# A change to a kernel

A Trainium2 kernel in raw Bass. Each change is traced through the code before it is run; then its result is given, and at the end why.

## The inputs

From the reference program:

~~~python
kernel_name = 'mk_perceiver_d1_seqx_r2_40a6de'
~~~

The reference program's inputs, by name, type and shape:

~~~text
x: float32 [4, 128, 512]
ctx_1024: float32 [4, 2048, 512]
L0_xattn_Wq: float32 [512, 512]
L0_xattn_bq: float32 [512]
L0_xattn_Wk: float32 [512, 512]
L0_xattn_bk: float32 [512]
L0_xattn_Wv: float32 [512, 512]
L0_xattn_bv: float32 [512]
L0_xattn_Wo: float32 [512, 512]
L0_xattn_bo: float32 [512]
L0_attn_Wq: float32 [512, 512]
L0_attn_Wk: float32 [512, 512]
L0_attn_Wv: float32 [512, 512]
L0_attn_Eq: float32 [129, 32]
L0_attn_Ek: float32 [129, 32]
L0_attn_Ev: float32 [129, 32]
L0_ffn_Wq: float32 [512, 512]
L0_ffn_bq: float32 [512]
L0_ffn_Wk: float32 [512, 512]
L0_ffn_bk: float32 [512]
L0_ffn_Wv: float32 [512, 512]
L0_ffn_bv: float32 [512]
L0_ffn_Wp: float32 [512, 512]
L0_ffn_bp: float32 [512]
L0_ffn_Wr: float32 [15, 512]
L0_ffn_br: float32 [15]
L0_ffn_Ws: float32 [2, 512]
L0_ffn_bs: float32 [2]
L0_ffn_temperature: float32 [16, 1, 1]
L0_ffn_query_embedding: float32 [16, 1, 32]
~~~

## The kernel

This version passes the check below. Parts that the changes do not touch are left out, as marked.

~~~python
from contextlib import ExitStack
import concourse.bass as bass
import numpy as np
from concourse import mybir
F32 = mybir.dt.float32
F32R = mybir.dt.float32r
BF16 = mybir.dt.bfloat16
ACT = mybir.ActivationFunctionType
ALU = mybir.AluOpType
AX = mybir.AxisListType
P = 128
B = 4
D = 512
C = D // P
H = 16
HD = D // H
J = P // HD
G = B * C
SK = 2048
T = SK // P
# ... lines 21 to 23 left out
SCALE = float(HD) ** -0.5
def program(nc, a, out):
    with ExitStack() as ctx:
        def sb(name, shape, dt=F32):
            return ctx.enter_context(nc.sbuf_tensor(name, shape, dt))
# ... lines 29 to 31 left out
        blocks = sb("blocks", [P, G, J, P])
        s_buf = sb("s_buf", [P, 2, B * H, P])
        raw = sb("raw", [P, C, D])
        x_hi = sb("x_hi", [P, C, D], F32R)
        x_lo = sb("x_lo", [P, C, D], F32R)
        w_hi = sb("w_hi", [P, 2, C, D], F32R)
        w_lo = sb("w_lo", [P, 2, C, D], F32R)
# ... lines 39 to 51 stand in the diff
        ek_parts = sb("ek_parts", [3 * HD, 3, 2 * P], BF16)
# ... lines 53 to 58 stand in the diff
        temp = sb("temp", [P, H])
        soft = sb("soft", [P, 3, H])
        rmax = sb("rmax", [P, B * H])
        rsum = sb("rsum", [P, B * H])
        rinv = sb("rinv", [P, B * H])
        w_gate = sb("w_gate", [P, C, NG])
# ... lines 65 to 68 left out
        ps = ctx.enter_context(nc.psum_tensor("ps", [P, 8, 512], F32))
# ... lines 70 to 73 left out
        y_ln0, y_ln = v_buf[:, 1], v_buf[:, 0]
# ... lines 75 to 80 left out
        k_parts = as_bf16(s_buf[:, 0, 32:56, :], 3 * 2048).rearrange("p (r c n) -> p r c n", r=3, c=C)
        q_pack = as_bf16(s_buf[:, 0, 0:32, :], 8192)
        k_pack = extra[:, :].bitcast(BF16)
        probs_t = s_buf[:, 1].rearrange("p (g j) q -> p g j q", j=J)
# ... lines 85 to 103 stand in the diff
        def schedule(eng, first, stage, last):
            first()
            stage(0, 0)
            with eng.Fori(0, (T - 4) // 2) as i:
# ... lines 108 to 170 left out
        def _(pe):
            mm = nc.tensor.matmul
            PARTS = ((0, 0), (0, 1), (1, 0))
            x_parts, w_parts = (x_hi, x_lo), (w_hi, w_lo)
            def transposes(y, banks, k):
                for c in range(C):
                    for b in range(B):
                        if c == 0:
                            pe.wait_ge(s["ln_done"], B * k + b + 1)
                        last = nc.tensor.transpose(ps[:, banks + c, b * P:(b + 1) * P], y[:, b, c * P:(c + 1) * P], ident[:])
                    last.then_inc(s["tr_done"], 1)
            def proj_t(slot, bank, done, hg):
                for n, (u, v) in enumerate(PARTS):
                    for c in range(C):
                        last = mm(ps[:, bank, :], w_parts[v][:, slot, c, hg * P:(hg + 1) * P], x_parts[u][:, c, :],
                                  start=n + c == 0, stop=n == 2 and c == C - 1)
                last.then_inc(done, 1)
            def proj_n(slot, bank, done, b):
                for n, (u, v) in enumerate(PARTS):
                    for c in range(C):
                        last = mm(ps[:, bank, :], x_parts[u][:, c, b * P:(b + 1) * P], w_parts[v][:, slot, c, :],
                                  start=n + c == 0, stop=n == 2 and c == C - 1)
                last.then_inc(done, 1)
# ... lines 194 to 200 left out
                pe.wait_ge(s["wsplit_lo"], n + 1)
            def project(t):
                pe.wait_ge(s["ctx_lo"], C * t + C)
# ... lines 204 to 209 stand in the diff
                        proj_n(1, n % 2, s["kv_psum"], n - 4)
            def score(t):
                for g in range(G):
                    b, hg = divmod(g, C)
# ... lines 214 to 219 left out
            def attend(t, p, first=False, final=False):
                for b in range(B):
# ... lines 222 to 226 left out
                    for hg in range(C):
                        for j in range(J):
                            h = hg * J + j
                            last = mm(ps[j * HD:(j + 1) * HD, 4 + b, hg * P:(hg + 1) * P],
                                      v_buf[:, p, b, h * HD:(h + 1) * HD], s_buf[:, p, b * H + h, :],
# ... lines 232 to 238 stand in the diff
                pe.wait_ge(s["wq_in"], 16)
                pe.wait_ge(s["x_hi_done"], C)
                for hg in range(C):
                    for c in range(C):
# ... lines 243 to 249 stand in the diff
                score(t + 1)
                attend(t, p, first=isinstance(t, int) and t == 0)
            def last():
                attend(T - 1, 1, final=True)
# ... lines 254 to 271 left out
            def relative(parts, pack, psum_done, drained):
                for n in range(16):
                    drained(n)
                    for i in range(8):
                        r = 8 * n + i
                        rows = pack[0:3 * HD, :].rearrange("p (n q) -> p n q", q=P)[:, :, r]
# ... lines 278 to 281 left out
            def rk_free(n):
# ... lines 283 to 286 left out
                else:
                    pe.wait_ge(s["rk_evac"], n - 7)
            def rq_free(n):
                if n < 8:
                    pe.wait_ge(s["rk_evac"], 8 + n + 1)
                else:
                    pe.wait_ge(s["rq_evac"], n - 7)
            pe.wait_ge(s["tab_l"], 2)
            pe.wait_ge(s["qpack_in"], 16 * 12)
            relative(ek_parts, q_pack, s["rk_psum"], rk_free)
# ... lines 297 to 332 stand in the diff
            pe.wait_ge(s["ev_in"], 16)
# ... lines 334 to 400 stand in the diff
                last.then_inc(s["g_psum"], 1)
            weight_ready(7)
            for b in range(B):
                pe.wait_ge(s["ot3_lo"], b + 1)
                out_proj(1, b, s["y_psum"], b)
        @block.scalar
        def _(act):
            copy = nc.scalar.copy
# ... lines 409 to 411 left out
            def weight_hi(n):
                act.wait_ge(s["wraw_in"], 16 * (n + 1))
                act.wait_ge(s[WEIGHTS[n][1]], WEIGHTS[n][2])
                copy(w_hi[:, n % 2], raw[:]).then_inc(s["wsplit_hi"], 1)
# ... lines 416 to 421 left out
            def kv_copy(t, p, n):
                act.wait_ge(s["kv_psum"], 8 * t + n + 1)
                if n < 4:
                    if not (isinstance(t, int) and t == 0):
                        act.wait_ge(s["s_psum"], 16 * t)
                    nc.scalar.activation(k_t[:, n, :], ps[:, n % 2, :], ACT.Identity,
                                         bias=cols[:, 1, n:n + 1]).then_inc(s["kv_evac"], 1)
# ... lines 429 to 440 left out
            def exp(t, p, b):
                act.wait_ge(s["sub_done"], 4 * t + b + 1)
                part = s_buf[:, p, b * H:(b + 1) * H, :]
                nc.scalar.activation(part, part, ACT.Exp).then_inc(s["exp_done"], 1)
            def first():
# ... lines 446 to 450 left out
                copy(w_hi[:, 1], wv_raw).then_inc(s["wkv_hi"], 1)
                ln_std(0)
                act.wait_ge(s["cols_in"], 16)
                act.wait_ge(s["tab_l"], 2)
                for n in range(8):
                    kv_copy(0, 0, n)
# ... lines 457 to 462 stand in the diff
                    kv_copy(t + 1, 1 - p, n)
                    if n in (1, 2, 3, 4):
                        exp(t, p, n - 1)
                if isinstance(t, int) and t == 0:
# ... lines 467 to 473 left out
            def split_hi(c, bank):
                copy(x_hi[:, c, :], ps[:, bank, :]).then_inc(s["x_hi_done"], 1)
# ... lines 476 to 503 left out
            for hg in range(C):
                act.wait_ge(s["kr"], hg + 1)
                copy(k_parts[:, 1, hg, :], kf[:, hg, :]).then_inc(s["km"], 1)
            weight_hi(4)
            for b in range(B):
                act.wait_ge(s["v2_psum"], b + 1)
                copy(v_buf[:, 1, b, :], ps[:, b, :]).then_inc(s["v2_evac"], 1)
            weight_hi(5)
            for n in range(16):
# ... lines 513 to 552 stand in the diff
        def _(pool):
            pool.memset(ident[:], 0.0).then_inc(s["ident_done"], 1)
            pool.wait_ge(s["ident_done"], 1)
            pool.affine_select(out=ident[:], in_=ident[:], compare_op=ALU.not_equal, fill=1.0, base=0,
                               pattern=[[-1, P]], channel_multiplier=1).then_inc(s["ident_done"], 1)
# ... lines 558 to 572 left out
            pool.tensor_tensor(x_res[:], x_res[:], bo, ALU.add).then_inc(s["xb_done"], 1)
            pool.wait_ge(s["bv_in"], 16)
            def v_bias(t, p):
                for b in range(B):
                    pool.wait_ge(s["kv_evac"], 8 * t + 4 + b + 1)
                    pool.tensor_tensor(v_buf[:, p, b, :], v_buf[:, p, b, :], bv_all, ALU.add).then_inc(s["v_ready"], 1)
            def ctx_split(t):
                for c in range(C):
                    pool.wait_ge(s["ctx_hi"], C * t + c + 1)
                    pool.tensor_tensor(x_lo[:, c, :], raw[:, c, :], x_hi[:, c, :], ALU.subtract).then_inc(s["ctx_lo"], 1)
# ... lines 583 to 600 stand in the diff
                r = r_all[:, :].rearrange("p (o q) -> p o q", o=1).broadcast_to([P, H, P])
                pool.tensor_tensor(part, part, r, ALU.mult).then_inc(s["attn_pool"], 1)
            def first():
# ... lines 604 to 637 stand in the diff
            def layer_norm(k, ready):
                for b in range(B):
                    ready(b)
                    nc.vector.bn_stats(stats[:, b, :], x_res[:, b, :]).then_inc(s["stats_done"], 1)
                for b in range(B):
                    dve.wait_ge(s["stats_done"], B * k + b + 1)
                    nc.vector.bn_aggr(mean_var[:, b, :], stats[:, b, :]).then_inc(s["mv_done"], 1)
                dve.wait_ge(s["mv_done"], B * (k + 1))
                nc.vector.tensor_scalar(rstd[:], mean_var[:, :, 1], EPS, None, ALU.add).then_inc(s["var_done"], 1)
                dve.wait_ge(s["std_done"], k + 1)
                nc.vector.reciprocal(rstd[:], rstd[:]).then_inc(s["rstd_done"], 1)
                dve.wait_ge(s["rstd_done"], k + 1)
                for b in range(B):
                    y = y_ln0 if k == 0 else y_ln
                    nc.vector.tensor_scalar(y[:, b, :], x_res[:, b, :], mean_var[:, b, 0:1], rstd[:, b:b + 1],
                                            ALU.subtract, ALU.mult).then_inc(s["ln_done"], 1)
            dve.wait_ge(s["wkv_hi"], 1)
            tt(w_lo[:, 0], wk_raw, w_hi[:, 0], ALU.subtract).then_inc(s["wkv_lo"], 1)
            for c in range(C):
                dve.wait_ge(s["ctx_hi"], c + 1)
                tt(x_lo[:, c, :], raw[:, c, :], x_hi[:, c, :], ALU.subtract).then_inc(s["ctx_lo"], 1)
            dve.wait_ge(s["wkv_hi"], 2)
            tt(w_lo[:, 1], wv_raw, w_hi[:, 1], ALU.subtract).then_inc(s["wkv_lo"], 1)
            dve.wait_ge(s["x_in"], 16)
# ... lines 662 to 670 stand in the diff
                                            cols[rows, 0, hg:hg + 1], SCALE, ALU.add, ALU.mult).then_inc(s["q_evac"], 1)
            dve.wait_ge(s["rel_in"], 32)
            tt(eq_rel, eq_rel, ek_rel, ALU.mult).then_inc(s["pos_mul"], 1)
            dve.wait_ge(s["pos_mul"], 1)
            nc.vector.tensor_reduce(pos[:], eq_rel, AX.X, ALU.add).then_inc(s["pos_done"], 1)
            dve.wait_ge(s["small_in"], 48)
            nc.vector.scalar_tensor_tensor(soft[:, 0], temp[:], -1.0, temp[:], ALU.mult, ALU.min).then_inc(s["soft_a"], 1)
            def over_heads(t):
                return t[:, :].rearrange("p (o q) -> p o q", o=1).broadcast_to([P, H, P])
            def maxima(t, p):
                for b in range(B):
                    dve.wait_ge(s["s_evac"], 16 * t + 4 * b + 4)
                    nc.vector.tensor_reduce(m_part[:, b, :], s_buf[:, p, b * H:(b + 1) * H, :].rearrange("p h q -> p q h"),
                                            AX.X, ALU.max).then_inc(s["max_done"], 1)
                dve.wait_ge(s["max_done"], 4 * t + 4)
                nc.vector.tensor_reduce(m_all[:], m_part[:, :, :].rearrange("p b q -> p q b"), AX.X,
                                        ALU.max).then_inc(s["m_ready"], 1)
            def softmax(t, p):
                dve.wait_ge(s["m_ready"], t + 1)
# ... lines 690 to 708 stand in the diff
                    tt(part, part, over_heads(r_all), ALU.mult).then_inc(s["attn_dve"], 1)
            def first():
                maxima(0, 0)
# ... lines 712 to 714 left out
            def last():
                softmax(T - 1, 1)
            schedule(dve, first, stage, last)
            def split_lo(c, bank, n):
                dve.wait_ge(s["x_hi_done"], C * n + c + 1)
                tt(x_lo[:, c, :], ps[:, bank, :], x_hi[:, c, :], ALU.subtract).then_inc(s["x_lo_done"], 1)
# ... lines 721 to 730 stand in the diff
                split_lo(c, 4 + c, 2)
            for hg in range(C):
                dve.wait_ge(s["qh"], hg + 1)
                tt(q_rest[:, hg, :], k_t[:, hg, :], q_parts[:, 0, hg, :], ALU.subtract).then_inc(s["qr"], 1)
            for hg in range(C):
                dve.wait_ge(s["qm"], hg + 1)
                tt(q_parts[:, 2, hg, :], q_rest[:, hg, :], q_parts[:, 1, hg, :], ALU.subtract).then_inc(s["ql"], 1)
            kf = v_buf[:, 0]
            for hg in range(C):
                dve.wait_ge(s["kf_evac"], hg + 1)
                for j in range(J):
                    rows = slice(j * HD, (j + 1) * HD)
# ... lines 743 to 752 left out
            for n in range(16):
                dve.wait_ge(s["rq_psum"], n + 1)
                pm = pos[:, 8 * n:8 * n + 8].rearrange("p (m o) -> p m o", o=1).broadcast_to([P, 8, B * H])
                tt(s_buf[:, 0, :, 8 * n:8 * n + 8].rearrange("p n m -> p m n"),
                   ps[:, n % 8, :].rearrange("p (m n) -> p m n", m=8), pm, ALU.add).then_inc(s["rq_evac"], 1)
            dve.wait_ge(s["rq_evac"], 16)
            def keys(t, b):
                return t[:, b * H:(b + 1) * H].rearrange("p (h o) -> p h o", o=1).broadcast_to([P, H, P])
            lg4 = s_buf[:, 0].rearrange("p (j c b) q -> p j c b q", j=J, c=C)
            for b in range(B):
                for hg in range(C):
# ... lines 764 to 787 stand in the diff
                    dst = out_t[j * HD:(j + 1) * HD, :, :, i]
                    tt(dst, ev_part[i * HD:(i + 1) * HD, :, :, j], dst, ALU.add).then_inc(s["ot2_done"], 1)
            dve.wait_ge(s["rinv2"], 1)
            for b in range(B):
# ... lines 792 to 836 stand in the diff
                part = ps[:, bank:bank + 4, :].rearrange("p a n -> p (a n)").rearrange("p (h m) -> p h m", m=P)
# ... lines 838 to 857 stand in the diff
            for b in range(B):
                dve.wait_ge(s["g_psum"], b + 1)
                tt(gate[:, b, :], ps[:, 4 + b, 0:NG], b_gate[:], ALU.add).then_inc(s["g_bias"], 1)
            dve.wait_ge(s["g_bias"], B)
            routed, shared = gate[:, :, 0:NR], gate[:, :, NR:NG]
            nc.vector.tensor_reduce(gtmp[:, :, 0], routed, AX.X, ALU.max).then_inc(s["g_max"], 1)
            nc.vector.tensor_reduce(gtmp[:, :, 1], shared, AX.X, ALU.max).then_inc(s["g_max"], 1)
            dve.wait_ge(s["g_max"], 2)
            tt(routed, routed, gtmp[:, :, 0:1].broadcast_to([P, B, NR]), ALU.subtract).then_inc(s["g_sub"], 1)
# ... lines 867 to 929 left out
~~~

## The check

Each version is built for the chip and then run in the instruction-level simulator with its race detector on. The run must end, and the outputs must be finite and agree with the reference within bounds. A version can fail by a data race, a semaphore race, a deadlock, NaN or inf, wrong values, a read of memory that it has not written, or a refusal by the build. The simulator fills memory that was never written with NaN and refuses most reads of bytes that still belong to an earlier tile.

## Change 1, to the kernel above

~~~diff
--- before.py
+++ after.py
@@ -39,13 +39,14 @@
         k_t = sb("k_t", [P, C, D])
         v_buf = sb("v_buf", [P, 2, B, D])
         extra = sb("extra", [P, 4096])
-        pool_tmp = extra[:, 0:2048]
+        pool_tmp = extra[:, 0:1024]
         bv_all = extra[:, 2048:2560]
         bo_all = extra[:, 2560:3072]
         m_part = extra[:, 3072:3584].rearrange("p (b q) -> p b q", b=B)
-        z_part = extra[:, 3584:3968].rearrange("p (n q) -> p n q", n=3)
+        z_part = extra[:, 1024:1536].rearrange("p (n q) -> p n q", n=4)
         ev_rel = extra[:, :].rearrange("p (l d) -> p l d", d=HD)
         bias3 = extra[:, 0:2048].rearrange("p (n e) -> p n e", n=4)
+        z_all = extra[:, 1536:1664]
         ident = sb("ident", [P, P])
         m_all = sb("m_all", [P, P])
         r_all = sb("r_all", [P, P])
@@ -53,6 +54,7 @@
         eq_parts = sb("eq_parts", [3 * HD, 3, 2 * P], BF16)
         pos = sb("pos", [P, P])
         cols = sb("cols", [P, 3, C])
+        bq_scaled = sb("bq_scaled", [P, C])
         stats = sb("stats", [P, B, 6])
         mean_var = sb("mean_var", [P, B, 2])
         rstd = sb("rstd", [P, B])
@@ -85,19 +87,19 @@
         lg = s_buf[:, 0].rearrange("p (n b) q -> p n b q", b=B)
         names = """x_in wq_in wk_in wv_in cols_in bv_in bo_in tab_in ctx_in ctx_hi ctx_lo wkv_hi wkv_lo wraw_in wsplit_hi wsplit_lo
             tab_h tab_r tab_m tab_l x_hi_done x_lo_done rel_in small_in
-            ident_done qzero stats_done mv_done var_done std_done rstd_done ln_done tr_done tr_evac q_psum q_evac xb_done
+            ident_done qzero stats_done mv_done var_done std_done rstd_done ln_done tr_done tr_evac q_psum q_evac q_evac_act bq_done xb_done
             pos_mul pos_done
             kv_psum kv_evac v_ready s_psum s_evac max_done m_ready sub_done exp_done
             sum_dve zadd zmore zpool z_done r_ready attn_dve attn_pool av_done
             ot_evac wo_psum x1_done
             ev_in qpack_in kpack_in qh qr qm ql kf_evac kh kr km kl
             q2_psum q2_evac q2_blocks k2_psum k2_blocks v2_psum v2_evac
-            rk_psum rk_evac rq_psum rq_evac lg_psum lg_done max2 sub2_dve sub2_pool exp2 sum2 rinv2
-            at_psum at_act at_dve av2 ev2 ot2_evac ot2_done back_psum back_mul x2_done
+            rk_psum rk_evac rq_psum rq_evac lg_psum lg_done max2 sub2 exp2 sum2 rinv2
+            at_psum at_done av2 ev2 ot2_evac ot2_done back_psum back_mul x2_done
             soft_a soft_b soft_c soft_d soft_e
             b3_in xp_done
-            q3_psum q3_bias q3_sq q3_ss q3_rt q3_rn q3_a q3_b q3_done q3t_psum q3t_evac k3_psum k3_blocks v3_psum v3_done
-            lg3_psum max3 sub3 exp3 sum3 rinv3 nrm3_dve nrm3_pool at3_psum at3_act at3_dve av3 ot3_evac ot3_hi ot3_lo
+            q3_psum q3_bias q3_sq q3_ss q3_rt q3_rn q3_rsp qe_done q3_a q3_done q3t_psum q3t_evac k3_psum k3_blocks k3_blocks_act v3_psum v3_done
+            lg3_psum max3 sub3 exp3 sum3 rinv3 rexp3 rb_psum ot3_done at3_psum at3_done av3 ot3_evac ot3_hi ot3_lo
             g_psum g_bias g_max g_sub g_exp g_top g_c1 g_c2 g_c3 g_c4 g_c5 g_c6 y_psum fin_done out_done""".split()
         s = {n: sem(n) for n in names}
         block = ctx.enter_context(nc.Block())
@@ -204,6 +206,8 @@
                 for n in range(8):
                     if n >= 2 or not (isinstance(t, int) and t == 0):
                         pe.wait_ge(s["kv_evac"], 8 * t + n - 1)
+                    if isinstance(t, int) and t == 0 and n % 4 == 0:
+                        pe.wait_ge(s["wkv_lo"], 1 + n // 4)
                     if n < 4:
                         proj_t(0, n % 2, s["kv_psum"], n)
                     else:
@@ -232,7 +236,6 @@
                                       start=first and hg == 0, stop=final and hg == C - 1, skip_group_check=True)
                     last.then_inc(s["av_done"], 1)
             def first():
-                pe.wait_ge(s["wkv_lo"], 2)
                 project(0)
                 pe.wait_ge(s["ident_done"], 2)
                 transposes(y_ln0, 4, 0)
@@ -243,7 +246,8 @@
                         last = mm(ps[:, 4 + hg, :], wq_raw[:, c, hg * P:(hg + 1) * P], x_t0[:, c, :],
                                   start=c == 0, stop=c == C - 1)
                     last.then_inc(s["q_psum"], 1)
-                pe.wait_ge(s["q_evac"], 16)
+                pe.wait_ge(s["q_evac"], 8)
+                pe.wait_ge(s["q_evac_act"], 8)
                 score(0)
             def stage(t, p):
                 project(t + 1)
@@ -297,36 +301,40 @@
             pe.wait_ge(s["kpack_in"], 16 * 12)
             relative(eq_parts, k_pack, s["rq_psum"], rq_free)
             pe.wait_ge(s["k2_blocks"], 16)
+            def logits(b):
+                for hg in range(C):
+                    g = b * C + hg
+                    if g < 4:
+                        pe.wait_ge(s["rq_evac"], 8 + g + 1)
+                    else:
+                        pe.wait_ge(s["lg_done"], g - 3)
+                    for j in range(J):
+                        mm(ps[:, hg, j * P:(j + 1) * P], s_buf[:, 1, (j * C + hg) * B + b, :], ident[:],
+                           start=j == 0, stop=False, is_transpose=True, skip_group_check=True)
+                    mm(ps[:, hg, :], k_t[:, hg, b * P:(b + 1) * P], blocks[:, g].rearrange("p j m -> p (j m)"),
+                       start=False, stop=True, skip_group_check=True).then_inc(s["lg_psum"], 1)
+            def attention_t(b):
+                pe.wait_ge(s["exp2"], b + 1)
+                for hg in range(C):
+                    g = b * C + hg
+                    if g < 4:
+                        pe.wait_ge(s["rq_evac"], 12 + g + 1)
+                    else:
+                        pe.wait_ge(s["at_done"], g - 3)
+                    for j in range(J):
+                        last = nc.tensor.transpose(ps[:, 4 + hg, j * P:(j + 1) * P], lg[:, j * C + hg, b, :], ident[:])
+                    last.then_inc(s["at_psum"], 1)
+            for b in range(B):
+                logits(b)
+            for b in range(B):
+                attention_t(b)
+            pe.wait_ge(s["lg_done"], G)
             for g in range(G):
                 b, hg = divmod(g, C)
-                if g < 8:
-                    pe.wait_ge(s["rq_evac"], 8 + g + 1)
-                else:
-                    pe.wait_ge(s["lg_done"], g - 7)
-                for j in range(J):
-                    mm(ps[:, g % 8, j * P:(j + 1) * P], s_buf[:, 1, (j * C + hg) * B + b, :], ident[:],
-                       start=j == 0, stop=False, is_transpose=True, skip_group_check=True)
-                mm(ps[:, g % 8, :], k_t[:, hg, b * P:(b + 1) * P], blocks[:, g].rearrange("p j m -> p (j m)"),
-                   start=False, stop=True, skip_group_check=True).then_inc(s["lg_psum"], 1)
-            for g in range(G):
-                if g < 4:
-                    pe.wait_ge(s["lg_done"], G)
-                else:
-                    pe.wait_ge(s["at_act"], (g - 4) // 2 + 1) if g % 2 == 0 else pe.wait_ge(s["at_dve"], (g - 4) // 2 + 1)
-                pe.wait_ge(s["exp2"], g // C + 1)
-                b, hg = divmod(g, C)
-                for j in range(J):
-                    last = nc.tensor.transpose(ps[:, g % 4, j * P:(j + 1) * P], lg[:, j * C + hg, b, :], ident[:])
-                last.then_inc(s["at_psum"], 1)
-            for g in range(G):
-                b, hg = divmod(g, C)
-                if g % 2 == 0:
-                    pe.wait_ge(s["at_act"], g // 2 + 1)
-                else:
-                    pe.wait_ge(s["at_dve"], g // 2 + 1)
+                pe.wait_ge(s["at_done"], g + 1)
                 for j in range(J):
                     h = hg * J + j
-                    last = mm(ps[j * HD:(j + 1) * HD, 4 + b, hg * P:(hg + 1) * P], v_buf[:, 1, b, h * HD:(h + 1) * HD],
+                    last = mm(ps[j * HD:(j + 1) * HD, b, hg * P:(hg + 1) * P], v_buf[:, 1, b, h * HD:(h + 1) * HD],
                               probs_t[:, g, j, :], start=hg == 0, stop=hg == C - 1, skip_group_check=True)
                 if hg == C - 1:
                     last.then_inc(s["av2"], 1)
@@ -334,67 +342,78 @@
             for bank in range(4):
                 for n in range(32):
                     l, i = bank * 32 + n, n % 4
-                    last = mm(ps[i * HD:(i + 1) * HD, bank, n // 4 * 64:(n // 4 + 1) * 64], ev_rel[:, l, :],
-                              probs_t[:, :, :, l].rearrange("p g j -> p (g j)"), start=n < 4, stop=n >= 28, skip_group_check=True)
+                    last = mm(ps[i * HD:(i + 1) * HD, 4 + bank, n // 4 * 64:(n // 4 + 1) * 64], ev_rel[:, l, :],
+                              probs_t[:, :, :, l].rearrange("p g j -> p (g j)"), start=n < 4, stop=n >= 28,
+                              skip_group_check=True)
                 last.then_inc(s["ev2"], 1)
-            for b in range(B):
-                pe.wait_ge(s["ot2_done"], 16)
-                for hg in range(C):
-                    last = nc.tensor.transpose(ps[:, 4 + b, hg * P:(hg + 1) * P], k_t[:, b, hg * P:(hg + 1) * P], ident[:])
+            pe.wait_ge(s["ot2_done"], 16)
+            for b in range(B):
+                for hg in range(C):
+                    last = nc.tensor.transpose(ps[:, b, hg * P:(hg + 1) * P], k_t[:, b, hg * P:(hg + 1) * P], ident[:])
                 last.then_inc(s["back_psum"], 1)
-            transposes(y_ln, 0, 2)
+            transposes(y_ln, 4, 2)
             pe.wait_ge(s["x_lo_done"], 3 * C)
             weight_ready(4)
             for b in range(B):
                 pe.wait_ge(s["back_mul"], b + 1)
-                proj_n(0, 4 + b, s["q3_psum"], b)
+                proj_n(0, b, s["q3_psum"], b)
             weight_ready(5)
             for hg in range(C):
-                proj_t(1, hg, s["k3_psum"], hg)
+                proj_t(1, 4 + hg, s["k3_psum"], hg)
             weight_ready(6)
             for b in range(B):
                 pe.wait_ge(s["q3_bias"], b + 1)
-                proj_n(0, 4 + b, s["v3_psum"], b)
-            for c in range(C):
-                pe.wait_ge(s["k3_blocks"], 4 * c + 4)
-                for b in range(B):
-                    pe.wait_ge(s["q3_done"], 1)
-                    last = nc.tensor.transpose(ps[:, c, b * P:(b + 1) * P], s_buf[:, 1, b * C + c, :], ident[:])
-                last.then_inc(s["q3t_psum"], 1)
-            pe.wait_ge(s["q3t_evac"], C)
-            for g in range(G):
-                b, hg = divmod(g, C)
-                if b == 1:
+                proj_n(0, b, s["v3_psum"], b)
+            pe.wait_ge(s["k3_blocks"], 8)
+            pe.wait_ge(s["k3_blocks_act"], 8)
+            for b in range(B):
+                pe.wait_ge(s["q3_done"], b + 1)
+                for c in range(C):
+                    last = nc.tensor.transpose(ps[:, 4 + c, b * P:(b + 1) * P], s_buf[:, 1, b * C + c, :], ident[:])
+            last.then_inc(s["q3t_psum"], 1)
+            def logits3(b):
+                bank = 4 * (b % 2)
+                if b == 0:
                     pe.wait_ge(s["v3_done"], B)
+                    pe.wait_ge(s["q3t_evac"], C)
                 if b >= 2:
                     pe.wait_ge(s["sub3"], b - 1)
-                mm(ps[:, 4 * (b % 2) + hg, :], s_buf[:, 1, 32 + 4 * hg + b, :],
-                   blocks[:, g].rearrange("p j m -> p (j m)"), start=True, stop=True).then_inc(s["lg3_psum"], 1)
-            for g in range(G):
-                if g < 4:
-                    pe.wait_ge(s["sub3"], B)
+                for hg in range(C):
+                    mm(ps[:, bank + hg, :], s_buf[:, 1, 32 + 4 * hg + b, :],
+                       blocks[:, b * C + hg].rearrange("p j m -> p (j m)"), start=True, stop=True).then_inc(s["lg3_psum"], 1)
+            def attention3_t(b):
+                pe.wait_ge(s["exp3"], b + 1)
+                if b < 2:
+                    pe.wait_ge(s["sub3"], b + 3)
                 else:
-                    pe.wait_ge(s["at3_act"] if g % 2 == 0 else s["at3_dve"], (g - 4) // 2 + 1)
-                if g // C < 2:
-                    pe.wait_ge(s["nrm3_dve"], g // C + 1)
-                else:
-                    pe.wait_ge(s["nrm3_pool"], g // C - 1)
-                for j in range(J):
-                    last = nc.tensor.transpose(ps[:, g % 4, j * P:(j + 1) * P], s_buf[:, 0, g * J + j, :], ident[:])
-                last.then_inc(s["at3_psum"], 1)
-            for g in range(G):
-                b, hg = divmod(g, C)
-                pe.wait_ge(s["at3_act"] if g % 2 == 0 else s["at3_dve"], g // 2 + 1)
-                for j in range(J):
-                    h = hg * J + j
-                    last = mm(ps[j * HD:(j + 1) * HD, 4 + b, hg * P:(hg + 1) * P], v_buf[:, 1, b, h * HD:(h + 1) * HD],
-                              probs_t[:, g, j, :], start=hg == 0, stop=hg == C - 1, skip_group_check=True)
-                if hg == C - 1:
-                    last.then_inc(s["av3"], 1)
+                    pe.wait_ge(s["at3_done"], C * (b - 1))
+                for hg in range(C):
+                    g = b * C + hg
+                    for j in range(J):
+                        last = nc.tensor.transpose(ps[:, 4 * (b % 2) + hg, j * P:(j + 1) * P], s_buf[:, 0, g * J + j, :],
+                                                   ident[:])
+                    last.then_inc(s["at3_psum"], 1)
+            for b in range(B):
+                logits3(b)
+            for b in range(B):
+                attention3_t(b)
+            for b in range(B):
+                pe.wait_ge(s["at3_done"], G)
+                for hg in range(C):
+                    for j in range(J):
+                        h = hg * J + j
+                        last = mm(ps[j * HD:(j + 1) * HD, b, hg * P:(hg + 1) * P], v_buf[:, 1, b, h * HD:(h + 1) * HD],
+                                  probs_t[:, b * C + hg, j, :], start=hg == 0, stop=hg == C - 1, skip_group_check=True)
+                last.then_inc(s["av3"], 1)
+            for b in range(B):
+                pe.wait_ge(s["rexp3"], b + 1)
+                for hg in range(C):
+                    last = nc.tensor.transpose(ps[:, 4 + b, hg * P:(hg + 1) * P], v_buf[:, 0, b, hg * P:(hg + 1) * P],
+                                               ident[:])
+                last.then_inc(s["rb_psum"], 1)
             pe.wait_ge(s["small_in"], 48)
             for b in range(B):
-                pe.wait_ge(s["ot3_evac"], b + 1)
-                pe.wait_ge(s["ot3_hi"], b + 1)
+                pe.wait_ge(s["ot3_done"], b + 1)
                 for hg in range(C):
                     last = mm(ps[:, 4 + b, 0:NG], k_t[:, b, hg * P:(hg + 1) * P], w_gate[:, hg, :],
                               start=hg == 0, stop=hg == C - 1)
@@ -457,6 +476,15 @@
                 for c in range(C):
                     act.wait_ge(s["tr_done"], c + 1)
                     copy(x_t0[:, c, :], ps[:, 4 + c, :]).then_inc(s["x_hi_done"], 1)
+                act.wait_ge(s["qzero"], 1)
+                act.wait_ge(s["bq_done"], 1)
+                for hg in range(C):
+                    act.wait_ge(s["q_psum"], hg + 1)
+                    for j in range(J // 2, J):
+                        rows = slice(j * HD, (j + 1) * HD)
+                        nc.scalar.activation(blocks[rows, hg::C, j, :], ps[rows, 4 + hg, :].rearrange("p (b q) -> p b q", b=B),
+                                             ACT.Identity, bias=bq_scaled[rows, hg:hg + 1],
+                                             scale=SCALE).then_inc(s["q_evac_act"], 1)
                 s_copy(0, 0)
             def stage(t, p):
                 for n in range(8):
@@ -513,40 +541,67 @@
                 act.wait_ge(s["rk_psum"], n + 1)
                 copy(s_buf[:, 1, :, 8 * n:8 * n + 8].rearrange("p n l -> p l n"),
                      ps[:, n % 8, :].rearrange("p (l n) -> p l n", l=8)).then_inc(s["rk_evac"], 1)
-            for b in range(B):
-                act.wait_ge(s["sub2_dve"] if b < 2 else s["sub2_pool"], b % 2 + 1)
+            def exp2(b):
+                act.wait_ge(s["sub2"], b + 1)
                 part = lg[:, :, b, :]
                 nc.scalar.activation(part, part, ACT.Exp, scale=SCALE).then_inc(s["exp2"], 1)
-            for g in range(0, G, 2):
-                act.wait_ge(s["at_psum"], g + 1)
-                copy(probs_t[:, g, :, :], ps[:, g % 4, :]).then_inc(s["at_act"], 1)
+            def at_copy(b):
+                for hg in range(C):
+                    act.wait_ge(s["at_psum"], C * b + hg + 1)
+                    copy(probs_t[:, C * b + hg, :, :], ps[:, 4 + hg, :]).then_inc(s["at_done"], 1)
+            exp2(0)
+            exp2(1)
+            exp2(2)
+            act.wait_ge(s["lg_psum"], G)
+            at_copy(0)
+            at_copy(1)
+            exp2(3)
+            at_copy(2)
+            at_copy(3)
             for b in range(B):
                 act.wait_ge(s["av2"], b + 1)
-                copy(k_t[:, b, :], ps[:, 4 + b, :]).then_inc(s["ot2_evac"], 1)
+                copy(k_t[:, b, :], ps[:, b, :]).then_inc(s["ot2_evac"], 1)
             ln_std(2)
             for c in range(C):
                 act.wait_ge(s["tr_done"], 2 * C + c + 1)
-                split_hi(c, c)
+                split_hi(c, 4 + c)
+            weight_hi(6)
             act.wait_ge(s["q3_bias"], B)
             nc.scalar.activation(s_buf[:, 1, 16:32, :], s_buf[:, 1, 0:16, :], ACT.Square).then_inc(s["q3_sq"], 1)
             act.wait_ge(s["q3_ss"], 1)
             nc.scalar.activation(rsum[:], rsum[:], ACT.Sqrt).then_inc(s["q3_rt"], 1)
-            weight_hi(6)
+            for hg in range(C):
+                act.wait_ge(s["k3_psum"], hg + 1)
+                for j in range(J // 2, J):
+                    rows = slice(j * HD, (j + 1) * HD)
+                    nc.scalar.activation(blocks[rows, hg::C, j, :], ps[rows, 4 + hg, :].rearrange("p (b q) -> p b q", b=B),
+                                         ACT.Identity, bias=cols[rows, 2, hg:hg + 1]).then_inc(s["k3_blocks_act"], 1)
             weight_hi(7)
+            act.wait_ge(s["q3t_psum"], 1)
             for c in range(C):
-                act.wait_ge(s["q3t_psum"], c + 1)
-                copy(s_buf[:, 1, 32 + 4 * c:36 + 4 * c, :], ps[:, c, :]).then_inc(s["q3t_evac"], 1)
-            for b in range(B):
+                copy(s_buf[:, 1, 32 + 4 * c:36 + 4 * c, :], ps[:, 4 + c, :]).then_inc(s["q3t_evac"], 1)
+            def exp3(b):
                 act.wait_ge(s["sub3"], b + 1)
                 part = s_buf[:, 0, b * H:(b + 1) * H, :]
                 nc.scalar.activation(part, part, ACT.Exp, scale=SCALE).then_inc(s["exp3"], 1)
-            for g in range(0, G, 2):
-                act.wait_ge(s["at3_psum"], g + 1)
-                copy(probs_t[:, g, :, :], ps[:, g % 4, :]).then_inc(s["at3_act"], 1)
+            def at3_copy(b):
+                for hg in range(C):
+                    act.wait_ge(s["at3_psum"], C * b + hg + 1)
+                    copy(probs_t[:, C * b + hg, :, :], ps[:, 4 * (b % 2) + hg, :]).then_inc(s["at3_done"], 1)
+            exp3(0)
+            exp3(1)
+            exp3(2)
+            act.wait_ge(s["lg3_psum"], G)
+            at3_copy(0)
+            exp3(3)
+            for b in range(1, B):
+                at3_copy(b)
             for b in range(B):
                 act.wait_ge(s["av3"], b + 1)
-                copy(k_t[:, b, :], ps[:, 4 + b, :]).then_inc(s["ot3_evac"], 1)
-                copy(x_hi[:, b, :], ps[:, 4 + b, :]).then_inc(s["ot3_hi"], 1)
+                copy(k_t[:, b, :], ps[:, b, :]).then_inc(s["ot3_evac"], 1)
+            for b in range(B):
+                act.wait_ge(s["ot3_done"], b + 1)
+                copy(x_hi[:, b, :], k_t[:, b, :]).then_inc(s["ot3_hi"], 1)
             act.wait_ge(s["g_sub"], 2)
             nc.scalar.activation(gate[:], gate[:], ACT.Exp).then_inc(s["g_exp"], 1)
         @block.gpsimd
@@ -583,18 +638,18 @@
             def weight_lo(n):
                 pool.wait_ge(s["wsplit_hi"], n + 1)
                 pool.tensor_tensor(w_lo[:, n % 2], raw[:], w_hi[:, n % 2], ALU.subtract).then_inc(s["wsplit_lo"], 1)
-            def sum_half(t, p):
+            def sum_last(t, p):
                 pool.wait_ge(s["exp_done"], 4 * t + 4)
                 acc = pool_tmp.rearrange("p (h q) -> p h q", q=P)
-                pool.tensor_tensor(acc, s_buf[:, p, 2 * H:3 * H, :], s_buf[:, p, 3 * H:4 * H, :],
-                                   ALU.add).then_inc(s["zadd"], 1)
-                for n, w in enumerate((8, 4, 2)):
-                    pool.wait_ge(s["zadd"], 4 * t + n + 1)
+                part = s_buf[:, p, 3 * H:4 * H, :]
+                pool.tensor_tensor(acc, part[:, 0:8], part[:, 8:16], ALU.add).then_inc(s["zadd"], 1)
+                for n, w in enumerate((4, 2)):
+                    pool.wait_ge(s["zadd"], 3 * t + n + 1)
                     pool.tensor_tensor(acc[:, 0:w], acc[:, 0:w], acc[:, w:2 * w], ALU.add).then_inc(s["zadd"], 1)
-                pool.wait_ge(s["zadd"], 4 * t + 4)
+                pool.wait_ge(s["zadd"], 3 * t + 3)
                 if not (isinstance(t, int) and t == 0):
-                    pool.wait_ge(s["z_done"], 2 * t)
-                pool.tensor_tensor(z_part[:, 2], acc[:, 0], acc[:, 1], ALU.add).then_inc(s["zpool"], 1)
+                    pool.wait_ge(s["z_done"], t)
+                pool.tensor_tensor(z_part[:, 3], acc[:, 0], acc[:, 1], ALU.add).then_inc(s["zpool"], 1)
             def normalise(t, p):
                 pool.wait_ge(s["r_ready"], t + 1)
                 part = s_buf[:, p, 3 * H:4 * H, :]
@@ -604,34 +659,28 @@
                 ctx_split(1)
                 v_bias(0, 0)
             def stage(t, p):
-                sum_half(t, p)
+                sum_last(t, p)
                 normalise(t, p)
                 if not (isinstance(t, int) and t == T - 2):
                     ctx_split(t + 2)
                 v_bias(t + 1, 1 - p)
             def last():
                 weight_lo(0)
-                sum_half(T - 1, 1)
+                sum_last(T - 1, 1)
                 normalise(T - 1, 1)
             schedule(pool, first, stage, last)
             for n in range(1, 6):
                 weight_lo(n)
-            for b in (2, 3):
-                pool.wait_ge(s["max2"], b + 1)
-                part = lg[:, :, b, :]
-                m = rmax[:, b * H:(b + 1) * H].rearrange("p (h o) -> p h o", o=1).broadcast_to([P, H, P])
-                pool.tensor_tensor(part, part, m, ALU.subtract).then_inc(s["sub2_pool"], 1)
             pool.wait_ge(s["ln_done"], 3 * B)
             pool.wait_ge(s["b3_in"], 16)
             bp = bias3[:, 3:4, :].broadcast_to([P, B, D])
             pool.tensor_tensor(x_res[:], x_res[:], bp, ALU.add).then_inc(s["xp_done"], 1)
+            pool.wait_ge(s["soft_d"], 1)
+            qe = bias3[:, 1, :].rearrange("p (h d) -> p h d", h=H)
+            pool.tensor_tensor(qe, qe, soft[:, 0, :].rearrange("p (h o) -> p h o", o=1).broadcast_to([P, H, HD]),
+                               ALU.mult).then_inc(s["qe_done"], 1)
             weight_lo(6)
             weight_lo(7)
-            for b in (2, 3):
-                pool.wait_ge(s["rinv3"], b + 1)
-                part = s_buf[:, 0, b * H:(b + 1) * H, :]
-                r = rinv[:, b * H:(b + 1) * H].rearrange("p (h o) -> p h o", o=1).broadcast_to([P, H, P])
-                pool.tensor_tensor(part, part, r, ALU.mult).then_inc(s["nrm3_pool"], 1)
         @block.vector
         def _(dve):
             tt = nc.vector.tensor_tensor
@@ -662,9 +711,10 @@
             layer_norm(0, lambda b: None)
             dve.wait_ge(s["qzero"], 1)
             dve.wait_ge(s["cols_in"], 16)
+            nc.vector.tensor_scalar(bq_scaled[:], cols[:, 0, :], SCALE, None, ALU.mult).then_inc(s["bq_done"], 1)
             for hg in range(C):
                 dve.wait_ge(s["q_psum"], hg + 1)
-                for j in range(J):
+                for j in range(J // 2):
                     rows = slice(j * HD, (j + 1) * HD)
                     nc.vector.tensor_scalar(blocks[rows, hg::C, j, :],
                                             ps[rows, 4 + hg, :].rearrange("p (b q) -> p b q", b=B),
@@ -690,19 +740,18 @@
                 for b in range(B):
                     part = s_buf[:, p, b * H:(b + 1) * H, :]
                     tt(part, part, over_heads(m_all), ALU.subtract).then_inc(s["sub_done"], 1)
-                for b in range(2):
+                for b in range(3):
                     dve.wait_ge(s["exp_done"], 4 * t + b + 1)
                     nc.vector.tensor_reduce(z_part[:, b, :], s_buf[:, p, b * H:(b + 1) * H, :].rearrange("p h q -> p q h"),
                                             AX.X, ALU.add).then_inc(s["sum_dve"], 1)
-                dve.wait_ge(s["sum_dve"], 2 * t + 2)
-                tt(z_part[:, 0], z_part[:, 0], z_part[:, 1], ALU.add).then_inc(s["z_done"], 1)
-                dve.wait_ge(s["z_done"], 2 * t + 1)
+                dve.wait_ge(s["sum_dve"], 3 * t + 3)
                 dve.wait_ge(s["zpool"], t + 1)
-                tt(z_part[:, 0], z_part[:, 0], z_part[:, 2], ALU.add).then_inc(s["z_done"], 1)
-                dve.wait_ge(s["z_done"], 2 * t + 2)
+                nc.vector.tensor_reduce(z_all[:], z_part.rearrange("p b q -> p q b"), AX.X,
+                                        ALU.add).then_inc(s["z_done"], 1)
+                dve.wait_ge(s["z_done"], t + 1)
                 if not (isinstance(t, int) and t == 0):
                     dve.wait_ge(s["attn_pool"], t)
-                nc.vector.reciprocal(r_all[:], z_part[:, 0]).then_inc(s["r_ready"], 1)
+                nc.vector.reciprocal(r_all[:], z_all[:]).then_inc(s["r_ready"], 1)
                 dve.wait_ge(s["r_ready"], t + 1)
                 for b in range(3):
                     part = s_buf[:, p, b * H:(b + 1) * H, :]
@@ -721,10 +770,11 @@
             for b in range(B):
                 split_lo(b, 4 + b, 1)
             dve.wait_ge(s["xb_done"], 1)
-            for b in range(B):
+            def residual1(b):
                 dve.wait_ge(s["wo_psum"], b + 1)
                 tt(x_res[:, b, :], ps[:, b, :], x_res[:, b, :], ALU.add).then_inc(s["x1_done"], 1)
-            layer_norm(1, lambda b: dve.wait_ge(s["x1_done"], b + 1))
+                dve.wait_ge(s["x1_done"], b + 1)
+            layer_norm(1, residual1)
             dve.wait_ge(s["soft_c"], 1)
             nc.vector.scalar_tensor_tensor(soft[:, 0], temp[:], 0.0, soft[:, 2], ALU.max, ALU.add).then_inc(s["soft_d"], 1)
             for c in range(C):
@@ -764,24 +814,20 @@
                     g = b * C + hg
                     dve.wait_ge(s["lg_psum"], g + 1)
                     part = lg4[:, :, hg, b, :]
-                    tt(part, ps[:, g % 8, :].rearrange("p (j m) -> p j m", j=J), part, ALU.add).then_inc(s["lg_done"], 1)
+                    tt(part, ps[:, hg, :].rearrange("p (j m) -> p j m", j=J), part, ALU.add).then_inc(s["lg_done"], 1)
                 dve.wait_ge(s["lg_done"], C * (b + 1))
                 part = lg[:, :, b, :]
                 nc.vector.tensor_reduce(rmax[:, b * H:(b + 1) * H], part, AX.X, ALU.max).then_inc(s["max2"], 1)
-                if b < 2:
-                    dve.wait_ge(s["max2"], b + 1)
-                    tt(part, part, keys(rmax, b), ALU.subtract).then_inc(s["sub2_dve"], 1)
+                dve.wait_ge(s["max2"], b + 1)
+                tt(part, part, keys(rmax, b), ALU.subtract).then_inc(s["sub2"], 1)
             for b in range(B):
                 dve.wait_ge(s["exp2"], b + 1)
                 nc.vector.tensor_reduce(rsum[:, b * H:(b + 1) * H], lg[:, :, b, :], AX.X, ALU.add).then_inc(s["sum2"], 1)
             dve.wait_ge(s["sum2"], B)
             nc.vector.reciprocal(rinv[:], rsum[:]).then_inc(s["rinv2"], 1)
-            for g in range(1, G, 2):
-                dve.wait_ge(s["at_psum"], g + 1)
-                nc.vector.tensor_copy(probs_t[:, g, :, :], ps[:, g % 4, :].rearrange("p (j q) -> p j q", j=J)).then_inc(s["at_dve"], 1)
             dve.wait_ge(s["ot2_evac"], B)
             dve.wait_ge(s["ev2"], 4)
-            ev_part = ps[:, 0:4, :].rearrange("p a n -> p (a n)").rearrange("p (q g j) -> p g q j", g=G, j=J)
+            ev_part = ps[:, 4:8, :].rearrange("p a n -> p (a n)").rearrange("p (q g j) -> p g q j", g=G, j=J)
             out_t = k_t[:, :, :].rearrange("p b (c q i) -> p (b c) q i", c=C, i=4)
             for i in range(4):
                 for j in range(J):
@@ -792,45 +838,46 @@
                 dve.wait_ge(s["back_psum"], b + 1)
                 r = rinv[:, b * H:(b + 1) * H].rearrange("p (j c o) -> p c j o", j=J, o=1).broadcast_to([P, C, J, HD])
                 tt(v_buf[:, 0, b, :].rearrange("p (c j d) -> p c j d", c=C, j=J),
-                   ps[:, 4 + b, :].rearrange("p (c j d) -> p c j d", c=C, j=J), r, ALU.mult).then_inc(s["back_mul"], 1)
-            for b in range(B):
+                   ps[:, b, :].rearrange("p (c j d) -> p c j d", c=C, j=J), r, ALU.mult).then_inc(s["back_mul"], 1)
+            def residual2(b):
                 dve.wait_ge(s["back_mul"], b + 1)
                 tt(x_res[:, b, :], x_res[:, b, :], v_buf[:, 0, b, :], ALU.add).then_inc(s["x2_done"], 1)
-            layer_norm(2, lambda b: dve.wait_ge(s["x2_done"], b + 1))
+                dve.wait_ge(s["x2_done"], b + 1)
+            layer_norm(2, residual2)
             for c in range(C):
-                split_lo(c, c, 3)
+                split_lo(c, 4 + c, 3)
             dve.wait_ge(s["b3_in"], 16)
             q3 = s_buf[:, 1, 0:16, :].rearrange("p (b a) n -> p b (a n)", b=B)
+            q3h = s_buf[:, 1, 0:16, :].rearrange("p a n -> p (a n)").rearrange("p (n d) -> p n d", d=HD)
+            sq = s_buf[:, 1, 16:32, :].rearrange("p a n -> p (a n)").rearrange("p (n d) -> p n d", d=HD)
             for b in range(B):
                 dve.wait_ge(s["q3_psum"], b + 1)
-                tt(q3[:, b, :], ps[:, 4 + b, :], bias3[:, 0, :], ALU.add).then_inc(s["q3_bias"], 1)
-            for hg in range(C):
-                dve.wait_ge(s["k3_psum"], hg + 1)
-                for j in range(J):
-                    rows = slice(j * HD, (j + 1) * HD)
-                    nc.vector.tensor_scalar(blocks[rows, hg::C, j, :],
-                                            ps[rows, hg, :].rearrange("p (b q) -> p b q", b=B),
-                                            cols[rows, 2, hg:hg + 1], None, ALU.add).then_inc(s["k3_blocks"], 1)
+                tt(q3[:, b, :], ps[:, b, :], bias3[:, 0, :], ALU.add).then_inc(s["q3_bias"], 1)
             dve.wait_ge(s["q3_sq"], 1)
-            sq = s_buf[:, 1, 16:32, :].rearrange("p a n -> p (a n)").rearrange("p (n d) -> p n d", d=HD)
             nc.vector.tensor_reduce(rsum[:], sq, AX.X, ALU.add).then_inc(s["q3_ss"], 1)
-            for b in range(B):
-                dve.wait_ge(s["v3_psum"], b + 1)
-                tt(v_buf[:, 1, b, :], ps[:, 4 + b, :], bias3[:, 2, :], ALU.add).then_inc(s["v3_done"], 1)
             dve.wait_ge(s["q3_rt"], 1)
             nc.vector.reciprocal(rinv[:], rsum[:]).then_inc(s["q3_rn"], 1)
             dve.wait_ge(s["q3_rn"], 1)
-            q3h = s_buf[:, 1, 0:16, :].rearrange("p a n -> p (a n)").rearrange("p (n d) -> p n d", d=HD)
-            tt(q3h, q3h, rinv[:, :].rearrange("p (n o) -> p n o", o=1).broadcast_to([P, B * H, HD]),
-               ALU.mult).then_inc(s["q3_a"], 1)
-            dve.wait_ge(s["q3_a"], 1)
-            tt(q3, q3, bias3[:, 1:2, :].broadcast_to([P, B, D]), ALU.add).then_inc(s["q3_b"], 1)
-            dve.wait_ge(s["q3_b"], 1)
-            dve.wait_ge(s["soft_d"], 1)
+            r = rinv[:, :].rearrange("p (b h) -> p b h", b=B)
+            tt(r, r, soft[:, 0:1, :].broadcast_to([P, B, H]), ALU.mult).then_inc(s["q3_rsp"], 1)
+            for hg in range(C):
+                dve.wait_ge(s["k3_psum"], hg + 1)
+                for j in range(J // 2):
+                    rows = slice(j * HD, (j + 1) * HD)
+                    nc.vector.tensor_scalar(blocks[rows, hg::C, j, :],
+                                            ps[rows, 4 + hg, :].rearrange("p (b q) -> p b q", b=B),
+                                            cols[rows, 2, hg:hg + 1], None, ALU.add).then_inc(s["k3_blocks"], 1)
+            dve.wait_ge(s["q3_rsp"], 1)
+            dve.wait_ge(s["qe_done"], 1)
             for b in range(B):
                 dst = q3h[:, b * H:(b + 1) * H, :]
-                last = tt(dst, dst, soft[:, 0, :].rearrange("p (h o) -> p h o", o=1).broadcast_to([P, H, HD]), ALU.mult)
-            last.then_inc(s["q3_done"], 1)
+                tt(dst, dst, rinv[:, b * H:(b + 1) * H].rearrange("p (h o) -> p h o", o=1).broadcast_to([P, H, HD]),
+                   ALU.mult).then_inc(s["q3_a"], 1)
+                dve.wait_ge(s["q3_a"], b + 1)
+                tt(q3[:, b, :], q3[:, b, :], bias3[:, 1, :], ALU.add).then_inc(s["q3_done"], 1)
+            for b in range(B):
+                dve.wait_ge(s["v3_psum"], b + 1)
+                tt(v_buf[:, 1, b, :], ps[:, b, :], bias3[:, 2, :], ALU.add).then_inc(s["v3_done"], 1)
             for b in range(B):
                 dve.wait_ge(s["lg3_psum"], C * (b + 1))
                 bank = 4 * (b % 2)
@@ -838,20 +885,20 @@
                 nc.vector.tensor_reduce(rmax[:, b * H:(b + 1) * H], part, AX.X, ALU.max).then_inc(s["max3"], 1)
                 dve.wait_ge(s["max3"], b + 1)
                 tt(s_buf[:, 0, b * H:(b + 1) * H, :], part, keys(rmax, b), ALU.subtract).then_inc(s["sub3"], 1)
-            for b in (2, 3, 0, 1):
-                n = (2, 3, 0, 1).index(b)
+            for b in range(B):
                 dve.wait_ge(s["exp3"], b + 1)
                 nc.vector.tensor_reduce(rsum[:, b * H:(b + 1) * H], s_buf[:, 0, b * H:(b + 1) * H, :], AX.X,
                                         ALU.add).then_inc(s["sum3"], 1)
-                dve.wait_ge(s["sum3"], n + 1)
+                dve.wait_ge(s["sum3"], b + 1)
                 nc.vector.reciprocal(rinv[:, b * H:(b + 1) * H], rsum[:, b * H:(b + 1) * H]).then_inc(s["rinv3"], 1)
-            for b in range(2):
-                dve.wait_ge(s["rinv3"], 3 + b)
-                part = s_buf[:, 0, b * H:(b + 1) * H, :]
-                tt(part, part, keys(rinv, b), ALU.mult).then_inc(s["nrm3_dve"], 1)
-            for g in range(1, G, 2):
-                dve.wait_ge(s["at3_psum"], g + 1)
-                nc.vector.tensor_copy(probs_t[:, g, :, :], ps[:, g % 4, :].rearrange("p (j q) -> p j q", j=J)).then_inc(s["at3_dve"], 1)
+                dve.wait_ge(s["rinv3"], b + 1)
+                nc.vector.tensor_copy(v_buf[:, 0, b, :].rearrange("p (h d) -> p h d", h=H),
+                                      rinv[:, b * H:(b + 1) * H].rearrange("p (h o) -> p h o", o=1)
+                                      .broadcast_to([P, H, HD])).then_inc(s["rexp3"], 1)
+            for b in range(B):
+                dve.wait_ge(s["ot3_evac"], b + 1)
+                dve.wait_ge(s["rb_psum"], b + 1)
+                tt(k_t[:, b, :], k_t[:, b, :], ps[:, 4 + b, :], ALU.mult).then_inc(s["ot3_done"], 1)
             for b in range(B):
                 dve.wait_ge(s["ot3_hi"], b + 1)
                 tt(x_lo[:, b, :], k_t[:, b, :], x_hi[:, b, :], ALU.subtract).then_inc(s["ot3_lo"], 1)
~~~

### Trace

1. Hunks in order.
 - Buffers: `pool_tmp` becomes 1024 columns, `z_part` moves to 1024:1536 with four rows, `z_all` takes 1536:1664, all in `extra`. `bq_scaled` is new at 16 bytes a partition.
 - Names: `q_evac_act`, `bq_done`, `sub2`, `at_done`, `q3_rsp`, `qe_done`, `k3_blocks_act`, `rexp3`, `rb_psum`, `ot3_done` and `at3_done` are added; several split names go.
 - PE: the `wkv_lo` wait is split. The q wait becomes 8 + 8. Second-attention logits use banks 0–3 and transposes 4–7; av2 uses 0–3 and ev2 4–7. q3/v3 use 0–3, k3 4–7. Third attention alternates bank halves, and `rb_psum` transposes are added.
 - ACT: takes half of the q and k3 evacuations and all probability copies.
 - Pool: `sum_last`, `qe`; loses its `sub2_pool` subtract and `nrm3_pool` normalise work.
 - DVE: three sums, one four-way reduce, fused residuals, a new q3 order, late normalisation.

2. `extra`. 0:1024, 1024:1536, 1536:1664, 2048:3072 and 3072:3584 are disjoint. The DMA waits for `k_pack`, `ev_rel` and `bias3` are in left-out lines. Whole SBUF cannot be totalled; the one new tensor, `bq_scaled`, holds 16 bytes a partition.

3. Are the `sum_last` counts right? Per t, `zadd` rises once, then for widths 4 and 2: three increments. Waits are 3t+1, 3t+2, 3t+3. At t=0: 1, 2, 3; at t=1: 4, 5, 6; at t=15: 46, 47, 48. The folds 16→8→4→2→1 cover every head. Row 3 of `z_part` is rewritten after `z_done` >= t, the reduce of t-1, now one increment per t. DVE writes rows 0–2, waits `sum_dve` 3t+3 and `zpool` t+1, so all four rows exist before the reduce into `z_all`; the reciprocal waits `z_done` t+1. The next write of `acc` comes after `normalise` has waited `r_ready`, which follows `zpool`.

4. First projection. n=0 waits `wkv_lo` 1 (wk split), n=4 waits 2 (wv split). DVE makes `wkv_lo` 1, then `ctx_lo`, then 2, and `project` already waits `ctx_lo`. No cycle appears.

5. Does the halved q evacuation collide? DVE reads partitions 0–63 of bank 4+hg, ACT 64–127. The Trainium skill's PSUM page says different quadrants of one bank may be accessed together, and that was measured clean. Each side increments 4×2 = 8, matching both waits before `score(0)`. ACT waits `qzero` and `bq_done`; DVE issues `bq_scaled` after layer norm 0, whose std comes from an earlier `ln_std(0)` on ACT. SCALE·x + SCALE·bias equals the DVE form. Whether a left-out line still asks `q_evac` for 16 is not visible.

6. Second logits. g=0 waits `rq_evac` 9, the drain of n=8 in bank 0; g=3 waits 12. g=4 waits `lg_done` 1 and g=15 waits 12, each freeing the bank of g-4. `attention_t` g=0 waits `rq_evac` 13 (bank 4); g=15 waits `at_done` 12. DVE's subtraction waits `max2` b+1, and `exp2(b)` waits `sub2` b+1.

7. `probs_t` lies over the rk data in `s_buf[:, 1]` that the logits still read. Could a copy overwrite it early? ACT has `act.wait_ge(s["lg_psum"], G)` before `at_copy(0)`, which closes it. Deadlock check: copies 0 and 1 need `exp2` 1 and 2 only, already issued; `exp2(3)` needs DVE only; `attention_t(2)` needs `exp2` 3 and `at_done` 5 to 8. All can be met.

8. av2 writes banks 0–3 after `pe.wait_ge(s["lg_done"], G)`. ev2 writes 4–7 after `at_done` 16, reached in the av2 loop. DVE now reads `ps[:, 4:8, :]`. The back transposes overwrite banks 0–3 after `ot2_done` 16, which DVE makes after `ot2_evac` 4. `transposes(y_ln, 4, 2)` overwrites 4–7 after the same wait. `split_hi` and `split_lo` both moved to 4+c.

9. q3 goes to bank b after `back_mul` b+1; k3 goes to 4–7 after `x_lo_done` 12. v3 reuses bank b after `q3_bias` b+1. `weight_hi(6)` now precedes the square on ACT; its second wait is set by `WEIGHTS`, left out. The raw load it needs follows splits that Pool makes before `ln_done` is waited, so no cycle is visible.

10. Is the q3 algebra kept? Before: (q·rinv + e)·soft. Now `rinv` is multiplied by soft, `qe` is e·soft, and q·rinv + qe follows. Pool's `qe` waits `b3_in` and `soft_d`; DVE waits `qe_done` and `q3_rsp`. Pool reaches `qe` after `ln_done` 12, before `weight_lo(6)`. The remaining in-place step waits `q3_a` b+1.

11. k3 blocks: 8 increments each side, both waited before the q3 transposes overwrite banks 4–7. `q3t_psum` rises once, and ACT waits 1 before four copies. `logits3(0)` waits `v3_done` 4 (banks 0–3 drained) and `q3t_evac` 4 (banks 4–7 drained). b=2 waits `sub3` 1 and b=3 waits 2.

12. Third transposes: b=0 waits `sub3` 3, since logits b=2 was last in banks 0–3; b=1 waits 4; b=2 waits `at3_done` 4; b=3 waits 8. ACT waits `lg3_psum` 16 before copying over `s_buf[:, 1]`. `exp3(3)` comes after `at3_copy(0)`, which needs only `exp3` 1 and `sub3` 3.

13. Late normalisation: does the layout match? `rexp3` fills `v_buf[:, 0, b, h*32+d]` with rinv of head h. Transposing 128 columns gives row j·32+d, column q, the same layout as the av output. Those bytes' former reader, the y_ln transposes, finished before `split_lo`. Banks 4–7 are free after `at3_done` 16. `ot3_done` follows `ot3_evac` and `rb_psum`; the gate matmul overwrites bank 4+b only after `ot3_done` b+1. ACT makes `x_hi` from the normalised `k_t` after the same semaphore, and DVE's `x_lo` follows `ot3_hi`, so bank b is evacuated before `out_proj`.

14. Fused residuals. `layer_norm` calls `ready(b)` before each bn_stats; `residual1` and `residual2` wait their own increments, so `x_res[:, b]` is complete. `y_ln` overwrites `v_buf[:, 0]` after all `x2_done`.

15. No fault appears in the printed lines. The riskiest new access is `probs_t` written over `s_buf[:, 1]` while logits read it, closed by `act.wait_ge(s["lg_psum"], G)`. What remains is in unseen waits and the shared q and k3 banks. The forecast is a pass.

Verdict before the run: it passes the check (chance of passing: 83 in 100).

### Result

The version passed the check.

## Why change 1 passed

A near version failed with a data race:

~~~text
PsumBankConflict: PSUM bank conflict (core 0): DVE READ(ps) and the earlier PE WRITE(ps) both use PSUM bank 4, partitions 0-31, and nothing orders them: the earlier instruction is PE instruction #3908 and engine DVE is only synchronized with PE instructions through #3889.
Prior Instruction I-2728 :  PE Matmult out=[dt.float32@ps_set+2432:[[4096, 128], [1, 128]]] in=[dt.float32@ident_set:[[128, 128], [1, 128]], dt.float32@s_buf_set+6144:[[16384, 128], [1, 128]]] start_tensor_calc=True stop_tensor_calc=True is_transpose=True tile_size=(128, 128) tile_position=(0, 0)  update:S[at_psum]++1
[cut]
~~~

From that version to this one:

~~~diff
--- before.py
+++ after.py
@@ -815,5 +815,5 @@
                     dve.wait_ge(s["lg_psum"], g + 1)
                     part = lg4[:, :, hg, b, :]
-                    tt(part, ps[:, g % 8, :].rearrange("p (j m) -> p j m", j=J), part, ALU.add).then_inc(s["lg_done"], 1)
+                    tt(part, ps[:, hg, :].rearrange("p (j m) -> p j m", j=J), part, ALU.add).then_inc(s["lg_done"], 1)
                 dve.wait_ge(s["lg_done"], C * (b + 1))
                 part = lg[:, :, b, :]
~~~

The most breakable place is the second logits. In the kernel before the change, PE wrote them to `ps[:, g % 8, ...]`, all eight banks, and the attention transposes began at `lg_done` G. Now `logits` writes banks 0–3, and `attention_t` writes `ps[:, 4 + hg, ...]` without waiting for every DVE addition. DVE therefore has to read the same low bank, as `ps[:, hg, :]` does. Its release, `pe.wait_ge(s["lg_done"], g - 3)`, covers bank reuse for g = 4 to 15.

The near version differs only by keeping `ps[:, g % 8, :]` on DVE. The named PE write starts at element 2432 = 4·512 + 384, and `s_buf` offset 6144 is row 48: b = 0, hg = 0, j = 3, in bank 4. The DVE read of bank 4 means g = 4 or 12. Likely it is g = 12: five matmuls each for g = 13, 14 and 15, then four transposes, make the 19 between #3889 and #3908. In the old kernel `lg_done` G ordered the transposes after these reads.

The deciding rule comes from the message, and the Trainium skill's PSUM page agrees: TensorE writing and VectorE reading one bank and quadrant must be ordered, whatever the bytes.

On a chip. No chip run of this version is shown, and a pass in the simulator leaves that open.

The trace in hindsight. Step 6 decided it, but only in part: it recounts the PE waits correctly and never quotes the DVE read `ps[:, hg, :]`, the line on which the near version fails. Step 15 names another access as the riskiest.

Two statements are false. Step 7: "copies 0 and 1 need `exp2` 1 and 2 only". They also need `lg_psum` 16, hence `lg_done` 12. Those additions run on DVE without `exp2(3)`, so the no-cycle finding stands. Step 12 errs alike: `at3_copy(0)` "needs only `exp3` 1 and `sub3` 3", yet it also waits for `lg3_psum` 16, so for `logits3(3)`. That in turn waits for `sub3` 2, which DVE makes without `exp3(3)`, so no cycle arises there either.

Steps 2, 5 and 9 rest partly on left-out lines: the DMA waits, other `q_evac` waits and `WEIGHTS`. The pass settles these doubts for the simulator, as it does the bank halves shared by ACT and DVE.

To carry over. When a producer's PSUM bank mapping changes and another stage is let into the freed banks early, check that each consumer's bank index moved too, and which wait orders its reads against the new writer.
